# A change to a kernel

A Trainium2 kernel in raw Bass. Each change is traced through the code before it is run; then its result is given, and at the end why.

## The inputs

From the reference program:

~~~python
kernel_name = 'mk_seq_preln_d2_jaxref_r4_cd4da0'
~~~

The reference program's inputs, by name, type and shape:

~~~text
L0_attn_x: float32 [8, 1024, 256]
L0_attn_w_qkv: float32 [768, 256]
L0_attn_w_o: float32 [256, 256]
L0_attn_ln1_g: float32 [256]
L0_attn_ln1_b: float32 [256]
L0_attn_ln2_g: float32 [256]
L0_attn_ln2_b: float32 [256]
L0_attn_mlp_w1: float32 [1024, 256]
L0_attn_mlp_b1: float32 [1024]
L0_attn_mlp_w2: float32 [256, 1024]
L0_attn_mlp_b2: float32 [256]
L0_ffn_W_r: float32 [256, 256]
L0_ffn_W_k: float32 [256, 256]
L0_ffn_W_v: float32 [256, 256]
L0_ffn_mu_r: float32 [256]
L0_ffn_mu_k: float32 [256]
L1_attn_in_proj_w: float32 [1024, 256]
L1_attn_conv_w: float32 [512, 1, 4]
L1_attn_x_proj_w: float32 [96, 512]
L1_attn_dt_proj_w: float32 [512, 64]
L1_attn_dt_proj_b: float32 [512]
L1_attn_A_log: float32 [512, 16]
L1_attn_D: float32 [512]
L1_attn_out_proj_w: float32 [256, 512]
L1_ffn_Wr: float32 [256, 8]
L1_ffn_br: float32 [8]
L1_ffn_W1: float32 [8, 256, 1024]
L1_ffn_b1: float32 [8, 1024]
L1_ffn_W2: float32 [8, 1024, 256]
L1_ffn_b2: float32 [8, 256]
~~~

## The kernel

This version passes the check below. Parts that the changes do not touch are left out, as marked.

~~~python
from contextlib import ExitStack
import concourse.bass as bass
from concourse import mybir
ALU = mybir.AluOpType
ACT = mybir.ActivationFunctionType
AX = mybir.AxisListType
F32 = mybir.dt.float32
BF16 = mybir.dt.bfloat16
U32 = mybir.dt.uint32
P = 128
CREDIT = 4
class Flag:
# ... lines 13 to 16 left out
    def value(self, place, at):
        part, k = place
# ... lines 19 to 26 left out
def but(n, flag):
    return flag, n
class Queue:
# ... lines 30 to 34 left out
    def wait(self, *flags):
        part = self.program.part
        for f in flags:
            f, back = f if isinstance(f, tuple) else (f, 0)
            self.items[part].append(("wait", f, (part, f.count[part] - back)))
    def do(self, fn, signal=None, apart=False):
        part = self.program.part
        if apart and self.items[part] and self.items[part][-1][0] == "wait":
            self.items[part].append(("hold", None, None))
        self.items[part].append(("do", fn, signal))
        if signal is not None:
            signal.count[part] += 1
# ... lines 47 to 63 left out
        self.part = "prologue"
# ... lines 65 to 78 left out
        for _ in short:
            pass
def build_block_stack(nc, d):
    BATCH, SEQ, D = d["x"].shape
    KD = D // P
    GT = 4
    G = GT * P
    GROUPS = SEQ // G
    HEADS, HD = 16, 16
    WINDOW = 128
    FF = d["mlp_w1T"].shape[1]
    KF = FF // P
    ED = d["out_wT"].shape[0]
    KE = ED // P
    NS = d["A_log"].shape[1]
    RANK = d["dt_wT"].shape[0]
    TAPS = d["conv_w"].shape[1]
    EXPERTS, _, MFF = d["W1"].shape
    KM = MFF // P
    EPS = 1e-5
    MASKED = -1e30
    QSCALE = float(HD) ** -0.5
    PAIRS = HEADS // 2
# ... lines 102 to 107 stand in the diff
        def sb(name, shape, dt=F32):
            return ctx.enter_context(nc.sbuf_tensor(name, shape, dt))
        def flag(name, step=1):
            f = Flag(nc, ctx, name, step)
# ... lines 112 to 114 left out
        banks = [ctx.enter_context(nc.psum_tensor(f"bank{i}", [P, 512], F32)) for i in range(8)]
        filled = [flag(f"filled{i}") for i in range(8)]
        drained = [flag(f"drained{i}") for i in range(8)]
        w_qkv = sb("w_qkv", [P, KD, 3 * D])
        w_o = sb("w_o", [P, KD, D])
        w_1 = sb("w_1", [P, KD, FF])
# ... lines 121 to 133 left out
        a_neg = sb("a_neg", [P, KE, NS])
        b2_rows = sb("b2_rows", [P, D])
        ident = sb("ident", [P, P])
# ... lines 137 to 141 left out
        spare = sb("spare", [P, 4])
        col = {}
        at_col = 0
        for name, n in (("ln1_g", KD), ("ln1_b", KD), ("ln2_g", KD), ("ln2_b", KD), ("mlp_b1", KF),
                        ("mu_r", KD), ("mu_k", KD), ("dt_b", KE), ("D", KE),
                        ("even", 1), ("odd", 1)):
            col[name] = vecs[:, at_col:at_col + n]
            at_col += n
        assert at_col <= 64
        x_in = sb("x_in", [P, GT, D])
        y = sb("y", [P, GT, D])
        z = sb("z", [P, GT, D])
        x1 = sb("x1", [P, GROUPS, GT, D])
        stats = sb("stats", [P, GT, 6])
        mean_var = sb("mean_var", [P, GT, 2])
        rstd = sb("rstd", [P, GT])
# ... lines 158 to 173 stand in the diff
        xp_tail = sb("xp_tail", [P, KE, TAPS - 1])
        zs = sb("zs", [P, KE, G])
        xc = sb("xc", [P, KE, G])
        dbc = sb("dbc", [RANK + 2 * NS, G])
        delta = sb("delta", [P, KE, G])
        u = sb("u", [P, KE, G])
        state = sb("state", [P, NS, KE])
        region_s = sb("region_s", [P, 4 * KE * H])
        bx = region_s[:, 0:2 * KE * H].rearrange("p (r e t) -> p r e t", r=2, e=KE)
# ... lines 183 to 188 stand in the diff
        mean = sb("mean", [P, KD])
        scores = sb("scores", [1, 8])
        top = sb("top", [1, 8])
        top_i = sb("top_i", [1, 8], U32)
        e_b1 = sb("e_b1", [P, KM])
        e_b2 = sb("e_b2", [1, D])
        c_dram = nc.dram_tensor("c_rows_dram", (NS, G), F32, kind="Internal").ap()
# ... lines 196 to 201 left out
        x_landed = flag("x_landed", 16)
        c_stored = flag("c_stored", 16)
        c_landed = [flag(f"c_landed{i}", 16) for i in range(2)]
        w_picked = flag("w_picked", 16)
# ... lines 206 to 217 stand in the diff
        x_view = d["x"].rearrange("b (g t p) c -> (b g) p t c", g=GROUPS, p=P)
        out_view = d["out"].rearrange("b (g t p) c -> (b g) p t c", g=GROUPS, p=P)
        def flat(ap):
            return ap.rearrange("p t c -> p (t c)")
        def normalize(src, dst, ready, free=()):
            dve.wait(ready, f["ln_stats"], f["ln_rstd"])
            for t in range(GT):
                dve.do(lambda e, at, t=t: e.bn_stats(stats[:, t, :], src[:, t, :]),
                       signal=f["ln_stats"] if t == GT - 1 else None)
            dve.wait(f["ln_stats"])
            for t in range(GT):
                dve.do(lambda e, at, t=t: e.bn_aggr(mean_var[:, t, :], stats[:, t, :]), apart=True,
                       signal=f["ln_stats"] if t == GT - 1 else None)
            pool.wait(f["ln_stats"], f["ln_out"])
            pool.do(lambda e, at: e.tensor_scalar(rstd[:, :], mean_var[:, :, 1], EPS, None, ALU.add),
                    apart=True, signal=f["ln_rstd"])
            pool.wait(f["ln_rstd"])
            pool.do(lambda e, at: e.tensor_tensor(rstd[:, :], rstd[:, :], power[:, :], ALU.pow),
                    signal=f["ln_rstd"])
            dve.wait(f["ln_rstd"], *filled[0:4], *free)
# ... lines 238 to 241 left out
        def transposed(src, pair, evacuate):
            pe.wait(f["ln_out"])
            for c in range(KD):
                bank = pair[c]
                pe.wait(drained[bank])
                for t in range(GT):
                    pe.do(lambda e, at, t=t, c=c, bank=bank: e.transpose(
                        banks[bank][:, t * P:(t + 1) * P], src[:, t, c * P:(c + 1) * P], ident[:, :]),
                        signal=filled[bank] if t == GT - 1 else None)
            for c in range(KD):
                act.wait(filled[pair[c]])
                act.do(evacuate(c, banks[pair[c]]), signal=drained[pair[c]])
        def product_T(bank, lhsT, rhs, parts, rows=P):
            pe.wait(drained[bank])
            for i in range(parts):
                pe.do(lambda e, at, i=i: e.matmul(banks[bank][0:rows, :], lhsT(i), rhs(i),
                                                  start=(i == 0), stop=(i == parts - 1)),
                      signal=filled[bank] if i == parts - 1 else None)
        def product_rows(bank, n, srcT, weight, parts, bias=None):
            pe.wait(drained[bank])
            for j in range(2):
                t = 2 * n + j
                for i in range(parts):
                    pe.do(lambda e, at, i=i, j=j, t=t: e.matmul(
                        banks[bank][:, j * D:(j + 1) * D], srcT(i, slice(t * P, (t + 1) * P)), weight(i),
                        start=(i == 0), stop=(i == parts - 1 and bias is None)),
                        signal=filled[bank] if (j == 1 and i == parts - 1 and bias is None) else None)
                if bias is not None:
                    pe.do(lambda e, at, j=j: e.matmul(
                        banks[bank][:, j * D:(j + 1) * D], ones_row[:, :], bias, start=False, stop=True),
# ... lines 272 to 278 stand in the diff
            yield 6
            normalize(y, z, f["ln_out"], [f["x2_ready"]])
            yield 6
# ... lines 282 to 295 stand in the diff
                bank = (2, 3, 0, 1)[m]
                product_T(bank, lambda i, m=m: w_qkv[:, i, m * P:(m + 1) * P],
                          lambda i: nT[:, i, 1:1 + G], KD)
                if m < KD:
                    act.wait(filled[bank], f["mix_used"], f["moe_used"])
                    for par, keep in enumerate(("even", "odd")):
                        act.do(lambda e, at, m=m, bank=bank, par=par, keep=keep: e.activation(
                            q_par[:, par, m, :], banks[bank][:, :], ACT.Copy, scale=col[keep]),
                            signal=drained[bank] if par else None)
                else:
                    dve.wait(filled[bank], f["carry_in"])
                    dve.do(lambda e, at, m=m, bank=bank: e.tensor_copy(
                        kT[:, m - KD, WINDOW:WINDOW + G], banks[bank][:, :]), signal=drained[bank])
                yield 1
            for n in range(GT // 2):
                bank = 2 + n
# ... lines 312 to 330 stand in the diff
                k, q = divmod(p, 4)
                rows = slice(32 * q, 32 * q + 32)
                mask = band_first if (g == 0 and c == 0) else band
                pe.wait(drained[bank])
# ... lines 335 to 337 left out
                for par in range(2):
                    pe.do(lambda e, at, par=par: e.matmul(
                        banks[bank][:, 256 * par:256 * par + 256],
                        q_par[rows, par, k, c * P:(c + 1) * P], kT[rows, k, c * P:(c + 2) * P],
                        start=False, stop=(par == 1), skip_group_check=True),
                        signal=filled[bank] if par == 1 else None)
                dve.wait(filled[bank])
# ... lines 345 to 409 stand in the diff
                dve.wait(filled[bank], f["ln_out"])
                dve.do(lambda e, at, n=n, bank=bank: e.tensor_tensor(
                    tiles(y, n), banks[bank][:, :], tiles(y, n), ALU.add), signal=drained[bank])
            yield 3
            dve.wait(drained[0], drained[1])
            pool.wait(drained[0], drained[1], f["x3_ready"])
            pool.do(lambda e, at: e.tensor_tensor(x1[:, g, :, :], x_in[:, :, :], y[:, :, :], ALU.add),
                    signal=f["base_sum"])
            if prefetch is not None:
                sp.wait(f["base_sum"])
                sp.do(lambda e, at: e.dma_start(
                    x_in[:, :, :], x_view[bass.ds(at["round"] * GROUPS + prefetch, 1)].rearrange(
                        "o p t c -> (o p) t c")), signal=x_landed)
            pool.wait(f["base_sum"])
            pool.do(lambda e, at: e.tensor_tensor(
                x1[:, g, :, :], x1[:, g, :, :],
                b2_rows[:, :].rearrange("p (o c) -> p o c", o=1).broadcast_to([P, GT, D]), ALU.add),
                signal=f["base_ready"])
            normalize(y, z, drained[1])
            yield 8
            transposed(z, (0, 1), lambda c, bank: lambda e, at: e.activation(
                nT[:, c, 1:1 + G], bank[:, :], ACT.Identity, bias=col["ln2_b"][:, c:c + 1],
                scale=col["ln2_g"][:, c:c + 1]))
            yield 4
            pe.wait(drained[0], drained[1], w_back)
            for m in range(KF):
# ... lines 436 to 442 stand in the diff
                if m % 4 == 3:
                    yield 4
            pe.wait(*drained[0:4])
            for n in range(GT // 2):
                bank = n
                product_rows(bank, n, lambda i, t: hT[:, i, t], lambda i: w_2[:, i, :], KF)
                dve.wait(filled[bank], f["base_ready"])
                dve.do(lambda e, at, n=n, bank=bank: e.tensor_tensor(
                    tiles(x1[:, g, :, :], n), banks[bank][:, :], tiles(x1[:, g, :, :], n), ALU.add),
                    signal=drained[bank])
                yield 3.5
            pe.do(lambda e, at: e.nop(), signal=f["mlp_used"])
            normalize(x1[:, g, :, :], z, drained[1])
            dve.wait(f["diff_ready"], f["mix_ready"])
            if g == 0:
                dve.do(lambda e, at: e.memset(nT[:, :, 0:1], 0.0), signal=f["front_zero"])
            else:
                dve.do(lambda e, at: e.tensor_copy(nT[:, :, 0:1], last_n[:, :, :]), signal=f["front_zero"])
            yield 7
            transposed(z, (0, 1), lambda c, bank: lambda e, at: e.activation(
                nT[:, c, 1:1 + G], bank[:, :], ACT.Copy))
            pool.wait(drained[0], drained[1], f["front_zero"], f["mlp_used"])
            pool.do(lambda e, at: e.tensor_tensor(diff, nT[:, :, 1:1 + G], nT[:, :, 0:G], ALU.subtract),
                    signal=f["diff_ready"])
            dve.wait(f["diff_ready"], f["mlp_used"])
            if g == 0:
                dve.do(lambda e, at: e.tensor_copy(last_n[:, :, :], nT[:, :, G:G + 1]))
# ... lines 470 to 475 left out
            pe.wait(but(2, f["mix_ready"]))
            for m in range(KD):
                bank = 2 + m
                product_T(bank, lambda i, m=m: w_k[:, i, m * P:(m + 1) * P],
                          lambda i: mixT[:, 1, i, :], KD)
                act.wait(filled[bank])
                act.do(lambda e, at, m=m, bank=bank: e.activation(
                    aT[:, m, :], banks[bank][:, :], ACT.Relu), signal=drained[bank])
                pool.wait(drained[bank])
                pool.do(lambda e, at, m=m: e.tensor_tensor(aT[:, m, :], aT[:, m, :], aT[:, m, :], ALU.mult),
                        signal=f["k_sq"])
            yield 2
            pe.wait(f["mix_ready"])
            for n in range(GT // 2):
                bank = n
                product_rows(bank, n, lambda i, t: mixT[:, 0, i, t], lambda i: w_r[:, i, :], KD)
                act.wait(filled[bank])
                act.do(lambda e, at, n=n, bank=bank: e.activation(
                    tiles(z, n), banks[bank][:, :], ACT.Tanh, scale=0.5), signal=drained[bank])
            pe.do(lambda e, at: e.nop(), signal=f["mix_used"])
            yield 2
            pe.wait(f["k_sq"])
            for n in range(GT // 2):
                bank = 2 + n
                product_rows(bank, n, lambda i, t: aT[:, i, t], lambda i: w_v[:, i, :], KD)
                dve.wait(filled[bank], drained[0], drained[1])
                dve.do(lambda e, at, n=n, bank=bank: e.scalar_tensor_tensor(
                    out=tiles(z, n), in0=tiles(z, n), scalar=1.0, in1=banks[bank][:, :],
                    op0=ALU.add, op1=ALU.mult), signal=drained[bank])
            for n in range(GT // 2):
                dve.wait(drained[2 + n])
                dve.do(lambda e, at, n=n: e.scalar_tensor_tensor(
                    out=tiles(x1[:, g, :, :], n), in0=tiles(z, n), scalar=0.5,
                    in1=tiles(x1[:, g, :, :], n), op0=ALU.mult, op1=ALU.add), signal=f["x2_ready"])
            pe.do(lambda e, at: e.nop(), signal=f["keys_used"])
            yield 3
        def middle(g):
            normalize(x1[:, g, :, :], z, f["x2_ready"])
            transposed(z, (0, 1), lambda c, bank: lambda e, at: e.activation(
                nT[:, c, 1:1 + G], bank[:, :], ACT.Copy))
            dve.wait(f["xp_used"], f["hc_used"], f["tail_ready"], f["hc_ready"])
            if g == 0:
# ... lines 518 to 522 left out
            for m in range(KE):
# ... lines 524 to 526 left out
                dve.wait(filled[bank], f["hc_ready"])
                dve.do(lambda e, at, m=m, bank=bank: e.tensor_copy(
                    xpT[:, m, TAPS - 1:TAPS - 1 + G], banks[bank][:, :]), signal=drained[bank])
            for m in range(KE):
                bank = (6, 7, 0, 1)[m]
                product_T(bank, lambda i, m=m: w_in[:, i, ED + m * P:ED + (m + 1) * P],
                          lambda i: nT[:, i, 1:1 + G], KD)
                act.wait(filled[bank], f["yg_ready"])
                act.do(lambda e, at, m=m, bank=bank: e.activation(
                    zs[:, m, :], banks[bank][:, :], ACT.Silu), signal=drained[bank])
            for m in range(KE):
                bank = 2 + m
                pe.wait(f["xp_ready"], drained[bank])
                product_T(bank, lambda i, m=m: conv_diag[:, m, i, :],
                          lambda i, m=m: xpT[:, m, i:i + G], TAPS)
                act.wait(filled[bank])
                act.do(lambda e, at, m=m, bank=bank: e.activation(
                    xc[:, m, :], banks[bank][:, :], ACT.Silu), signal=drained[bank])
            pe.do(lambda e, at: e.nop(), signal=f["xp_used"])
            if g == 0:
                pool.wait(f["xp_used"])
                pool.do(lambda e, at: e.tensor_copy(xp_tail[:, :, :], xpT[:, :, G:G + TAPS - 1]),
                        apart=True, signal=f["tail_ready"])
            pe.wait(drained[2], drained[3], drained[4], drained[5])
            product_T(6, lambda i: w_x[:, i, :], lambda i: xc[:, i, :], KE, rows=RANK + 2 * NS)
            act.wait(filled[6], c_stored)
            act.do(lambda e, at: e.activation(dbc[:, :], banks[6][0:RANK + 2 * NS, :], ACT.Copy),
                   signal=drained[6])
            sp.wait(drained[6], *c_landed)
            sp.do(lambda e, at: e.dma_start(c_dram, dbc[RANK + NS:RANK + 2 * NS, :]), signal=c_stored)
            sp.wait(c_stored)
            load_c(0)
            pe.wait(drained[6])
            for m in range(KE):
                bank = 2 + m
                product_T(bank, lambda i, m=m: w_dt[:, m * P:(m + 1) * P], lambda i: dbc[0:RANK, :], 1)
                dve.wait(filled[bank], f["yg_used"])
# ... lines 564 to 572 left out
            for m in range(KE):
                bank = 2 + m
                dve.wait(but(KE - 1 - m, f["sp_ln"]))
                dve.do(lambda e, at, m=m, bank=bank: e.scalar_tensor_tensor(
                    out=delta[:, m, :], in0=banks[bank][:, :], scalar=col["dt_b"][:, m:m + 1],
                    in1=delta[:, m, :], op0=ALU.add, op1=ALU.max), signal=drained[bank])
            for m in range(KE):
                dve.wait(drained[2 + m])
                dve.do(lambda e, at, m=m: e.tensor_tensor(
                    u[:, m, :], delta[:, m, :], xc[:, m, :], ALU.mult), signal=f["u_ready"])
        def load_c(block):
            half, n0 = divmod(block, NS // CB)
            sp.wait(f["hc_ready"])
            sp.do(lambda e, at: e.dma_start(
                c_rows[:, block % 2, :, :],
# ... lines 588 to 669 stand in the diff
                bank = n
                product_rows(bank, n, lambda i, t: delta[:, i, t], lambda i: w_out[:, i, :], KE)
                dve.wait(filled[bank], out_stored)
                dve.do(lambda e, at, n=n, bank=bank: e.tensor_tensor(
                    tiles(x3[:, g, :, :], n), banks[bank][:, :], tiles(x1[:, g, :, :], n), ALU.add),
                    signal=drained[bank])
            pe.do(lambda e, at: e.nop(), signal=f["yg_used"])
            dve.wait(drained[0], drained[1])
            dve.do(lambda e, at: e.memset(spare[:, 2:3], 0.0), signal=f["x3_ready"])
            normalize(x3[:, g, :, :], z, f["x3_ready"])
            act.wait(f["mean_sum"])
            transposed(z, (2, 3), lambda c, bank: lambda e, at: e.activation(
                y4T[:, c, g * G:(g + 1) * G], bank[:, :], ACT.Copy, accum_out=sums[:, g, c:c + 1]))
        def route():
            dve.wait(drained[2], drained[3])
            dve.do(lambda e, at: e.tensor_tensor(mean[:, :], sums[:, 0, :], sums[:, 1, :], ALU.add),
                   signal=f["mean_sum"])
            dve.wait(f["mean_sum"])
            dve.do(lambda e, at: e.tensor_scalar(mean[:, :], mean[:, :], 1.0 / SEQ, None, ALU.mult),
                   signal=f["mean_ready"])
            pe.wait(f["mean_ready"], drained[0])
            for k in range(KD):
# ... lines 692 to 695 left out
            dve.wait(filled[0], f["pick_ready"])
# ... lines 697 to 702 left out
            sp.wait(f["pick_ready"], f["mlp_used"], f["moe_used"])
# ... lines 704 to 714 left out
        def expert(more):
            pe.wait(w_picked, *drained)
            for g in range(GROUPS):
                for m in range(KM):
                    bank = 2 + m % 6
                    product_T(bank, lambda i, m=m: w_1[:, i, m * P:(m + 1) * P],
                              lambda i, g=g: y4T[:, i, g * G:(g + 1) * G], KD)
                    act.wait(filled[bank], f["moe_used"], w_picked, f["mix_used"])
                    act.do(lambda e, at, m=m, bank=bank: e.activation(
                        hT[:, m, :], banks[bank][:, :], ACT.Relu, bias=e_b1[:, m:m + 1]),
                        signal=drained[bank])
                pe.wait(*drained)
                for n in range(GT // 2):
                    bank = n
                    product_rows(bank, n, lambda i, t: hT[:, i, t], lambda i: w_2[:, i, :], KM,
                                 bias=e_b2[:, :])
                    dve.wait(filled[bank], f["x3_ready"])
                    dve.do(lambda e, at, g=g, n=n, bank=bank: e.tensor_tensor(
                        tiles(x3[:, g, :, :], n), banks[bank][:, :], tiles(x3[:, g, :, :], n), ALU.add),
                        signal=drained[bank])
                pe.do(lambda e, at: e.nop(), signal=f["moe_used"])
                sp.wait(drained[0], drained[1])
                sp.do(lambda e, at, g=g: e.dma_start(
                    out_view[bass.ds(at["round"] * GROUPS + g, 1)].rearrange("o p t c -> (o p) t c"),
                    x3[:, g, :, :]), signal=out_stored)
            if more:
                sp.wait(f["moe_used"])
# ... lines 742 to 747 left out
        def alone(stream):
            for _ in stream:
                pass
        pg.part = "prologue"
# ... lines 752 to 754 left out
        for part, last in (("body", False), ("epilogue", True)):
# ... lines 756 to 798 left out
        def _(e):
# ... lines 800 to 804 left out
            run(e, sp)
            e.wait_ge(out_stored.sem, out_stored.step * (CREDIT + BATCH * GROUPS))
        @block.gpsimd
# ... lines 808 to 814 stand in the diff
            e.memset(kT[:, :, :], 0.0).then_inc(s_chain, 1)
            e.wait_ge(s_chain, 3)
            e.affine_select(out=ident[:, :], in_=ident[:, :], compare_op=ALU.not_equal, fill=1.0, base=0,
# ... lines 818 to 823 left out
            e.tensor_copy(ident_bf[:, :], ident[:, :])
# ... lines 825 to 830 left out
        def _(e):
            e.memset(col["even"], 0.0).then_inc(s_dve, 1)
# ... lines 833 to 838 left out
            e.tensor_scalar(col["odd"], col["even"], -1.0, QSCALE, ALU.mult, ALU.add).then_inc(s_dve, 1)
# ... lines 840 to 849 left out
        def _(e):
            e.wait_ge(s_w, 16 * len(WEIGHTS))
            e.activation(a_neg[:, :, :], a_neg[:, :, :], ACT.Exp).then_inc(s_act, 1)
            e.wait_ge(s_act, 1)
            e.activation(a_neg[:, :, :], a_neg[:, :, :], ACT.Copy, scale=-1.0).then_inc(s_act, 1)
# ... lines 855 to 857 left out
        def _(e):
# ... lines 859 to 897 left out
~~~

## The check

Each version is built for the chip and then run in the instruction-level simulator with its race detector on. The run must end, and the outputs must be finite and agree with the reference within bounds. A version can fail by a data race, a semaphore race, a deadlock, NaN or inf, wrong values, a read of memory that it has not written, or a refusal by the build. The simulator fills memory that was never written with NaN and refuses most reads of bytes that still belong to an earlier tile.

## Change 1, to the kernel above

~~~diff
--- before.py
+++ after.py
@@ -102,6 +102,7 @@
     H = G // 2
     CB = 4
     RING, LAG = 4, 2
+    ATT = 2.2
     FRONT_US, SCAN_US = 150.0, 96.0
     assert WINDOW == P and SEQ % G == 0 and HD == 16
     with ExitStack() as ctx:
@@ -158,16 +159,15 @@
         nT = sb("nT", [P, KD, 1 + G])
         last_n = sb("last_n", [P, KD, 1])
         kT = sb("kT", [P, KD, WINDOW + G])
-        v_pad = sb("v_pad", [P, 1 + GT, PAIRS, 2, 2, HD])
+        v_rows = sb("v_rows", [P, 1 + GT, D])
         neg_max = sb("neg_max", [P, HEADS])
-        den = sb("den", [P, HEADS])
+        den = sb("den", [P, 2, HEADS])
         rden = sb("rden", [P, HEADS])
         aT = sb("aT", [P, KD, G])
         probT = sb("probT", [P, 2, 2, 2 * P])
-        region_f = sb("region_f", [P, 5120])
+        region_f = sb("region_f", [P, KF * G])
         q_par = region_f[:, 0:4 * G].rearrange("p (a k t) -> p a k t", a=2, k=KD)
         prob = region_f[:, 4 * G:4 * G + 2048].rearrange("p (r a k) -> p r a k", r=RING, a=2)
-        dgs = region_f[:, 4 * G + 2048:4 * G + 3072].rearrange("p (r a k) -> p r a k", r=RING, a=2)
         hT = region_f[:, 0:KF * G].rearrange("p (f t) -> p f t", t=G)
         mixT = region_f[:, 0:4 * G].rearrange("p (a k t) -> p a k t", a=2, k=KD)
         diff = region_f[:, 4 * G:6 * G].rearrange("p (k t) -> p k t", k=KD)
@@ -183,6 +183,7 @@
         hc = region_s[:, 2 * KE * H:4 * KE * H].rearrange("p (r e t) -> p r e t", r=2, e=KE)
         xpT = region_s[:, 0:KE * (TAPS - 1 + G)].rearrange("p (e t) -> p e t", e=KE)
         c_rows = sb("c_rows", [P, 2, CB, H])
+        decay = sb("decay", [P, RING, 2, H])
         x3 = sb("x3", [P, GROUPS, GT, D])
         y4T = sb("y4T", [P, KD, SEQ])
         sums = sb("sums", [P, GROUPS, KD])
@@ -206,12 +207,12 @@
         w_back = flag("w_back", 16)
         out_stored = flag("out_stored", 16)
         f = {n: flag(n) for n in (
-            "ln_stats", "ln_rstd", "ln_out", "carry_in", "q_ready", "kv_ready", "keys_used",
-            "neg_max_ready", "rden_ready", "diag_ready", "turned", "probT_ready", "probT_used",
+            "ln_stats", "ln_rstd", "ln_out", "carry_in", "keys_used",
+            "neg_max_ready", "rden_ready", "probT_used",
             "aT_ready", "y1_ready", "base_sum", "base_ready", "mlp_used", "x1_ready",
             "last_ready", "front_zero", "diff_ready", "mix_ready", "mix_used", "k_sq", "gated", "x2_ready",
             "xp_ready", "xp_used", "tail_ready", "xc_ready", "sp_in", "sp_exp", "sp_ln", "u_ready",
-            "bx_ready", "h_ready", "hc_ready", "hc_used", "state_ready", "yd_ready", "yg_ready", "yg_used",
+            "bx_ready", "decay_ready", "h_ready", "hc_ready", "hc_used", "state_ready", "yd_ready", "yg_ready", "yg_used",
             "x3_ready", "mean_sum", "mean_ready", "max_ready", "pick_ready", "moe_used", "out_ready")}
         pg = Program([ctx.enter_context(nc.semaphore(f"held{n}")) for n in range(5)])
         pe, act, dve, pool, sp = pg.pe, pg.act, pg.dve, pg.pool, pg.sp
@@ -272,7 +273,7 @@
                         signal=filled[bank] if j == 1 else None)
         def tiles(t, n):
             return flat(t[:, 2 * n:2 * n + 2, :])
-        ROWS_B, DECAY, Y = 4, 5, (6, 7)
+        ROWS_B, Y = (4, 5), (6, 7)
         def front(s, g, prefetch):
             normalize(x_in, y, x_landed, [f["base_ready"]])
             dve.wait(f["ln_out"])
@@ -282,14 +283,13 @@
             transposed(z, (0, 1), lambda c, bank: lambda e, at: e.activation(
                 nT[:, c, 1:1 + G], bank[:, :], ACT.Identity, bias=col["ln1_b"][:, c:c + 1],
                 scale=col["ln1_g"][:, c:c + 1]))
-            pool.wait(f["keys_used"], f["kv_ready"])
+            pool.wait(f["keys_used"], drained[3])
             if g == 0:
                 pool.do(lambda e, at: e.memset(kT[:, :, 0:WINDOW], 0.0), apart=True)
-                pool.do(lambda e, at: e.memset(v_pad[:, 0, :, :, :, :], 0.0), signal=f["carry_in"])
+                pool.do(lambda e, at: e.memset(v_rows[:, 0, :], 0.0), signal=f["carry_in"])
             else:
                 pool.do(lambda e, at: e.tensor_copy(kT[:, :, 0:WINDOW], kT[:, :, G:G + WINDOW]), apart=True)
-                pool.do(lambda e, at: e.tensor_copy(v_pad[:, 0, :, :, :, :], v_pad[:, GT, :, :, :, :]),
-                        signal=f["carry_in"])
+                pool.do(lambda e, at: e.tensor_copy(v_rows[:, 0, :], v_rows[:, GT, :]), signal=f["carry_in"])
             yield 4
             pe.wait(drained[0], drained[1])
             for m in range(2 * KD):
@@ -312,19 +312,11 @@
                 product_rows(bank, n, lambda i, t: nT[:, i, 1 + t.start:1 + t.stop],
                              lambda i: w_qkv[:, i, 2 * D:3 * D], KD)
                 dve.wait(filled[bank], f["carry_in"])
-                for j in range(2):
-                    for par in range(2):
-                        dve.do(lambda e, at, n=n, j=j, par=par, bank=bank: e.tensor_copy(
-                            v_pad[:, 1 + 2 * n + j, :, par, par, :],
-                            banks[bank][:, j * D:(j + 1) * D].rearrange(
-                                "p (a b d) -> p a b d", b=2, d=HD)[:, :, par, :]),
-                            signal=(drained[bank] if n < GT // 2 - 1 else f["kv_ready"])
-                            if (j == 1 and par == 1) else None)
+                dve.do(lambda e, at, n=n, bank=bank: e.tensor_copy(
+                    flat(v_rows[:, 1 + 2 * n:3 + 2 * n, :]), banks[bank][:, :]), signal=drained[bank])
                 yield 1.5
-            dve.wait(f["kv_ready"])
-            dve.do(lambda e, at: e.memset(spare[:, 0:1], 0.0), signal=drained[3])
             work = [(c, p) for c in range(GT) for p in range(PAIRS)]
-            pe.wait(f["kv_ready"], drained[0], drained[1], drained[2], drained[3])
+            pe.wait(*drained[0:4])
             def scores_of(n):
                 c, p = work[n]
                 bank, r = n % 2, n % RING
@@ -345,65 +337,73 @@
                 dve.do(lambda e, at: e.tensor_reduce(
                     neg_max[:, 2 * p:2 * p + 2], banks[bank][:, :].rearrange("p (a k) -> p a k", a=2),
                     AX.X, ALU.max, negate=True), signal=f["neg_max_ready"])
-                act.wait(f["neg_max_ready"], but(RING - LAG - 1, drained[2]))
+                act.wait(f["neg_max_ready"], but(RING - LAG, filled[2]))
                 for par in range(2):
                     h = 2 * p + par
                     act.do(lambda e, at, par=par, h=h: e.activation(
                         prob[:, r, par, :], banks[bank][:, 256 * par:256 * par + 256], ACT.Exp,
-                        bias=neg_max[:, h:h + 1], accum_out=den[:, h:h + 1]),
+                        bias=neg_max[:, h:h + 1], accum_out=den[:, c % 2, h:h + 1]),
                         signal=drained[bank] if par else None)
-                dve.wait(drained[bank])
-                dve.do(lambda e, at: e.reciprocal(rden[:, 2 * p:2 * p + 2], den[:, 2 * p:2 * p + 2]),
-                       signal=f["rden_ready"])
-                pool.wait(f["rden_ready"], but(RING - LAG - 1, drained[2]))
-                pool.do(lambda e, at: e.tensor_tensor(
-                    dgs[:, r, :, :],
-                    ident[:, :].rearrange("p (o k) -> p o k", o=1).broadcast_to([P, 2, P]),
-                    rden[:, 2 * p:2 * p + 2].rearrange("p (a o) -> p a o", o=1).broadcast_to([P, 2, P]),
-                    ALU.mult), signal=f["diag_ready"])
-            def turn(n, ahead):
+            def turn(n):
                 bank, r = 2, n % RING
-                pe.wait(drained[bank], but(ahead, f["diag_ready"]))
+                pe.wait(drained[bank], drained[n % 2])
                 for par in range(2):
                     for half in range(2):
-                        pe.do(lambda e, at, par=par, half=half: e.matmul(
+                        pe.do(lambda e, at, par=par, half=half: e.transpose(
                             banks[bank][:, (2 * par + half) * P:(2 * par + half + 1) * P],
-                            prob[:, r, par, half * P:(half + 1) * P], dgs[:, r, par, :],
-                            start=True, stop=True), signal=filled[bank] if par and half else None)
-                act.wait(filled[bank], but(1, f["probT_used"]) if n else f["probT_used"])
+                            prob[:, r, par, half * P:(half + 1) * P], ident[:, :]),
+                            signal=filled[bank] if par and half else None)
+                act.wait(filled[bank], f["probT_used"])
                 act.do(lambda e, at: e.activation(
                     flat(probT[:, n % 2, :, :]), banks[bank][:, :], ACT.Copy), signal=drained[bank])
             def values_of(n):
                 c, p = work[n]
                 bank = 3
-                k, q = divmod(p, 4)
                 if p == 0:
                     pe.wait(drained[bank])
                 pe.wait(drained[2])
                 for i, (par, half) in enumerate(((0, 0), (0, 1), (1, 0), (1, 1))):
+                    h = 2 * p + par
                     last = filled[bank] if p == PAIRS - 1 else f["probT_used"]
-                    pe.do(lambda e, at, i=i, par=par, half=half: e.matmul(
-                        banks[bank][32 * q:32 * q + 32, k * P:(k + 1) * P],
-                        v_pad[:, c + half, p, par, :, :].rearrange("p b d -> p (b d)"),
+                    pe.do(lambda e, at, par=par, half=half, h=h: e.matmul(
+                        banks[bank][:, h * HD:(h + 1) * HD],
                         probT[:, n % 2, par, half * P:(half + 1) * P],
-                        start=(i == 0), stop=(i == 3)), signal=last if i == 3 else None)
+                        v_rows[:, c + half, h * HD:(h + 1) * HD],
+                        start=(half == 0), stop=(half == 1)), signal=last if i == 3 else None)
                 if p == PAIRS - 1:
-                    act.wait(filled[bank], f["k_sq"])
-                    act.do(lambda e, at: e.activation(
-                        aT[:, :, c * P:(c + 1) * P],
-                        banks[bank][:, 0:KD * P].rearrange("p (k t) -> p k t", k=KD), ACT.Copy),
-                        signal=drained[bank])
-                    pe.wait(drained[bank])
                     pe.do(lambda e, at: e.nop(), signal=f["probT_used"])
-            for n in range(len(work) + LAG + 1):
+                    dve.wait(filled[bank], filled[2])
+                    dve.do(lambda e, at: e.reciprocal(rden[:, :], den[:, c % 2, :]), signal=f["rden_ready"])
+                    dve.wait(f["rden_ready"])
+                    dve.do(lambda e, at: e.tensor_tensor(
+                        z[:, c % 2, :].rearrange("p (h k) -> p h k", k=HD),
+                        banks[bank][:, 0:D].rearrange("p (h k) -> p h k", k=HD),
+                        rden[:, :].rearrange("p (h o) -> p h o", o=1).broadcast_to([P, HEADS, HD]),
+                        ALU.mult), signal=drained[bank])
+            def turn_out(c):
+                bank = 2
+                pe.wait(drained[bank], drained[3])
+                for k in range(KD):
+                    pe.do(lambda e, at, k=k: e.transpose(
+                        banks[bank][:, k * P:(k + 1) * P], z[:, c % 2, k * P:(k + 1) * P], ident[:, :]),
+                        signal=filled[bank] if k == KD - 1 else None)
+                act.wait(filled[bank], f["k_sq"])
+                act.do(lambda e, at: e.activation(
+                    aT[:, :, c * P:(c + 1) * P],
+                    banks[bank][:, 0:KD * P].rearrange("p (k t) -> p k t", k=KD), ACT.Copy),
+                    signal=drained[bank])
+            for n in range(len(work) + LAG + 2):
+                if LAG + 1 <= n <= len(work) + LAG:
+                    values_of(n - LAG - 1)
+                if n > LAG + 1 and (n - LAG - 1) % PAIRS == 0:
+                    turn_out((n - LAG - 1) // PAIRS - 1)
+                if LAG <= n < len(work) + LAG:
+                    turn(n - LAG)
                 if n < len(work):
                     scores_of(n)
-                if LAG <= n < len(work) + LAG:
-                    turn(n - LAG, min(LAG, len(work) - 1 - (n - LAG)))
-                if n >= LAG + 1:
-                    values_of(n - LAG - 1)
-                yield 2.2
+                yield ATT
             pe.do(lambda e, at: e.nop(), signal=f["keys_used"])
+            pe.wait(drained[2])
             for n in range(GT // 2):
                 bank = n
                 product_rows(bank, n, lambda i, t: aT[:, i, t], lambda i: w_o[:, i, :], KD)
@@ -436,7 +436,7 @@
                 bank = (2, 3, 0, 1)[m % 4]
                 product_T(bank, lambda i, m=m: w_1[:, i, m * P:(m + 1) * P],
                           lambda i: nT[:, i, 1:1 + G], KD)
-                act.wait(filled[bank], f["keys_used"], f["diag_ready"])
+                act.wait(filled[bank], f["keys_used"])
                 act.do(lambda e, at, m=m, bank=bank: e.activation(
                     hT[:, m, :], banks[bank][:, :], ACT.Gelu, bias=col["mlp_b1"][:, m:m + 1]),
                     signal=drained[bank])
@@ -588,82 +588,108 @@
                 c_dram[n0 * CB:(n0 + 1) * CB, half * H:(half + 1) * H].rearrange(
                     "(o n) t -> o n t", o=1).broadcast_to([P, CB, H])), signal=c_landed[block % 2])
         def scan(g):
-            steps = [(half, n) for half in range(2) for n in range(NS)]
+            steps = [(half, n, part) for half in range(2) for n in range(NS) for part in range(2)]
+            def place(k):
+                half, n, part = steps[k]
+                return half, n, part, slice(2 * part, 2 * part + 2), slice(half * H, (half + 1) * H)
             def rows_b(i):
-                half, n = steps[i]
+                half, n, _, _, ts = place(2 * i)
+                bank = ROWS_B[i % 2]
                 sel = ident[RANK:RANK + 2 * NS, RANK + n:RANK + n + 1].broadcast_to([2 * NS, P])
-                pe.wait(drained[ROWS_B])
-                pe.do(lambda e, at: e.matmul(banks[ROWS_B][:, 0:H], sel,
-                                             dbc[RANK:RANK + 2 * NS, half * H:(half + 1) * H],
-                                             start=True, stop=True), signal=filled[ROWS_B])
-            def times_b(i, part, behind):
-                half, n = steps[i]
-                es = slice(2 * part, 2 * part + 2)
-                dve.wait(filled[ROWS_B], f["u_ready"], but(behind, f["hc_ready"]), but(1, f["state_ready"]),
-                         f["xp_used"], f["tail_ready"])
+                pe.wait(drained[bank])
+                pe.do(lambda e, at: e.matmul(banks[bank][:, 0:H], sel, dbc[RANK:RANK + 2 * NS, ts],
+                                             start=True, stop=True), signal=filled[bank])
+            def times_b(k):
+                half, n, part, es, ts = place(k)
+                bank = ROWS_B[k // 2 % 2]
+                dve.wait(filled[bank], f["u_ready"], but(2 if k > 1 else 0, f["hc_ready"]),
+                         but(1 if k > 1 else 0, f["state_ready"]), f["xp_used"], f["tail_ready"])
                 dve.do(lambda e, at: e.tensor_tensor(
-                    bx[:, i % 2, es, :], u[:, es, half * H:(half + 1) * H],
-                    banks[ROWS_B][:, 0:H].rearrange("p (o t) -> p o t", o=1).broadcast_to([P, 2, H]),
-                    ALU.mult), signal=drained[ROWS_B] if part else f["bx_ready"])
+                    bx[:, k // 2 % 2, es, :], u[:, es, ts],
+                    banks[bank][:, 0:H].rearrange("p (o t) -> p o t", o=1).broadcast_to([P, 2, H]),
+                    ALU.mult), signal=drained[bank] if part else f["bx_ready"])
+            def decays(k):
+                half, n, part, es, ts = place(k)
+                act.wait(f["u_ready"], but(1 if k > 3 else 0, f["h_ready"]))
+                for j in range(2):
+                    act.do(lambda e, at, j=j: e.activation(
+                        decay[:, k % RING, j, :], delta[:, 2 * part + j, ts], ACT.Exp,
+                        scale=a_neg[:, 2 * part + j, n:n + 1]), signal=f["decay_ready"] if j else None)
+            def run_h(k):
+                half, n, part, es, ts = place(k)
+                first = g == 0 and half == 0
+                dve.wait(but(min(2, len(steps) - 1 - k), f["decay_ready"]), but(1, f["state_ready"]))
+                if part == 0 or k == len(steps) - 1:
+                    dve.wait(f["bx_ready"], drained[ROWS_B[0]], drained[ROWS_B[1]])
+                for j in range(2):
+                    m = 2 * part + j
+                    dve.do(lambda e, at, j=j, m=m: e.tensor_tensor_scan(
+                        bx[:, k // 2 % 2, m, :], decay[:, k % RING, j, :], bx[:, k // 2 % 2, m, :],
+                        0.0 if first else state[:, n, m:m + 1], ALU.mult, ALU.add),
+                        signal=f["h_ready"] if j else None)
+            def times_c(k):
+                half, n, part, es, ts = place(k)
+                i = k // 2
+                pool.wait(f["h_ready"], but(2, f["hc_used"]), c_landed[i // CB % 2])
+                pool.do(lambda e, at: e.tensor_tensor(
+                    hc[:, i % 2, es, :], bx[:, i % 2, es, :],
+                    c_rows[:, (i // CB) % 2, i % CB:i % CB + 1, :].broadcast_to([P, 2, H]), ALU.mult),
+                    signal=f["hc_ready"])
+            def keep_state(k):
+                half, n, part, es, ts = place(k)
+                if not (g == GROUPS - 1 and half == 1):
+                    act.wait(f["h_ready"])
+                    act.do(lambda e, at: e.activation(
+                        state[:, n, es], bx[:, k // 2 % 2, es, H - 1], ACT.Copy), signal=f["state_ready"])
+            def sum_n(k):
+                half, n, part, es, ts = place(k)
+                bank = Y[part]
+                if n == 0:
+                    pe.wait(drained[bank])
+                pe.wait(f["hc_ready"])
+                pe.do(lambda e, at: e.matmul(
+                    banks[bank][:, :], ident[:, :], flat(hc[:, k // 2 % 2, es, :]),
+                    start=(n == 0), stop=(n == NS - 1)),
+                    signal=filled[bank] if n == NS - 1 else f["hc_used"])
+                if n == NS - 1:
+                    pe.do(lambda e, at: e.nop(), signal=f["hc_used"])
+            def gate(half):
+                ts = slice(half * H, (half + 1) * H)
+                for m in range(KE):
+                    bank, j = Y[m // 2], m % 2
+                    dve.wait(filled[bank])
+                    dve.do(lambda e, at, m=m, bank=bank, j=j: e.scalar_tensor_tensor(
+                        out=xc[:, m, ts], in0=xc[:, m, ts], scalar=col["D"][:, m:m + 1],
+                        in1=banks[bank][:, j * H:(j + 1) * H], op0=ALU.mult, op1=ALU.add),
+                        signal=drained[bank] if j else None)
+                dve.wait(drained[Y[0]], drained[Y[1]], f["decay_ready"])
+                dve.do(lambda e, at: e.tensor_tensor(
+                    delta[:, :, ts], xc[:, :, ts], zs[:, :, ts], ALU.mult), signal=f["yg_ready"])
             pe.wait(drained[6])
-            rows_b(0)
-            times_b(0, 0, 0)
-            times_b(0, 1, 0)
-            rows_b(1)
-            for i, (half, n) in enumerate(steps):
-                if i % CB == 0 and i // CB + 1 < 2 * NS // CB:
-                    load_c(i // CB + 1)
-                for part in range(2):
-                    es = slice(2 * part, 2 * part + 2)
-                    act.wait(drained[DECAY], f["u_ready"])
-                    for j in range(2):
-                        act.do(lambda e, at, j=j, half=half, n=n, part=part: e.activation(
-                            banks[DECAY][:, j * H:(j + 1) * H],
-                            delta[:, 2 * part + j, half * H:(half + 1) * H], ACT.Exp,
-                            scale=a_neg[:, 2 * part + j, n:n + 1]), signal=filled[DECAY] if j else None)
-                    dve.wait(filled[DECAY], drained[ROWS_B] if i == 0 else but(0, f["bx_ready"]))
-                    for j in range(2):
-                        m = 2 * part + j
-                        first = g == 0 and half == 0
-                        dve.do(lambda e, at, j=j, m=m, n=n, i=i, first=first: e.tensor_tensor_scan(
-                            bx[:, i % 2, m, :], banks[DECAY][:, j * H:(j + 1) * H], bx[:, i % 2, m, :],
-                            0.0 if first else state[:, n, m:m + 1], ALU.mult, ALU.add),
-                            signal=drained[DECAY] if j else None)
-                    pool.wait(drained[DECAY], but(3, f["hc_used"]), c_landed[i // CB % 2])
-                    pool.do(lambda e, at, i=i, es=es: e.tensor_tensor(
-                        hc[:, i % 2, es, :], bx[:, i % 2, es, :],
-                        c_rows[:, (i // CB) % 2, i % CB:i % CB + 1, :].broadcast_to([P, 2, H]), ALU.mult),
-                        signal=f["hc_ready"])
-                    if n == 0:
-                        pe.wait(drained[Y[part]])
-                    pe.wait(f["hc_ready"])
-                    pe.do(lambda e, at, i=i, es=es, n=n, part=part: e.matmul(
-                        banks[Y[part]][:, :], ident[:, :], flat(hc[:, i % 2, es, :]),
-                        start=(n == 0), stop=(n == NS - 1)),
-                        signal=filled[Y[part]] if n == NS - 1 else f["hc_used"])
-                    if n == NS - 1:
-                        pe.do(lambda e, at: e.nop(), signal=f["hc_used"])
-                    if not (g == 1 and half == 1):
-                        act.wait(drained[DECAY])
-                        act.do(lambda e, at, i=i, n=n, es=es: e.activation(
-                            state[:, n, es], bx[:, i % 2, es, H - 1], ACT.Copy), signal=f["state_ready"])
-                    if i + 1 < len(steps):
-                        times_b(i + 1, part, 2)
-                        if part and i + 2 < len(steps):
-                            rows_b(i + 2)
-                if n == NS - 1:
-                    for m in range(KE):
-                        bank, j = Y[m // 2], m % 2
-                        dve.wait(filled[bank])
-                        dve.do(lambda e, at, m=m, bank=bank, j=j, half=half: e.scalar_tensor_tensor(
-                            out=xc[:, m, half * H:(half + 1) * H], in0=xc[:, m, half * H:(half + 1) * H],
-                            scalar=col["D"][:, m:m + 1], in1=banks[bank][:, j * H:(j + 1) * H],
-                            op0=ALU.mult, op1=ALU.add), signal=drained[bank] if j else None)
-                    dve.wait(drained[Y[0]], drained[Y[1]], filled[DECAY])
-                    dve.do(lambda e, at, half=half: e.tensor_tensor(
-                        delta[:, :, half * H:(half + 1) * H], xc[:, :, half * H:(half + 1) * H],
-                        zs[:, :, half * H:(half + 1) * H], ALU.mult), signal=f["yg_ready"])
-                yield 3.0
+            for i in range(2):
+                rows_b(i)
+            for k in range(2):
+                decays(k)
+            times_b(0)
+            for k in range(len(steps) + 1):
+                if k < len(steps):
+                    if k % (2 * CB) == 0 and k // (2 * CB) + 1 < 2 * NS // CB:
+                        load_c(k // (2 * CB) + 1)
+                    if k + 2 < len(steps):
+                        decays(k + 2)
+                    if k + 1 < len(steps):
+                        times_b(k + 1)
+                    run_h(k)
+                if k:
+                    sum_n(k - 1)
+                    keep_state(k - 1)
+                if k < len(steps):
+                    times_c(k)
+                    if k % 2 == 0 and k and k // 2 + 1 < 2 * NS:
+                        rows_b(k // 2 + 1)
+                if k and k % (2 * NS) == 0:
+                    gate(k // (2 * NS) - 1)
+                yield 1.5
         def back(g):
             pe.wait(f["yg_ready"])
             for n in range(GT // 2):
@@ -808,7 +834,7 @@
         def _(e):
             e.memset(ident[:, :], 0.0).then_inc(s_chain, 1)
             e.memset(band[:, :, :, :], 0.0).then_inc(s_chain, 1)
-            e.memset(v_pad[:, :, :, :, :, :], 0.0)
+            e.memset(v_rows[:, :, :], 0.0)
             e.memset(spare[:, :], 0.0)
             e.memset(ones_row[:, :], 1.0)
             e.memset(power[:, :], -0.5)
~~~

### Trace

1. Hunks in order.
   - Constants: `ATT` is added.
   - Buffers: `v_pad` becomes `v_rows`, `den` gets two slots, `region_f` becomes `KF * G`, `dgs` goes, and `decay` [P, 4, 2, H] arrives.
   - Flags: several go, and `decay_ready` is added. `ROWS_B` becomes banks 4 and 5.
   - Front: the carry-in copy uses `v_rows`, and V is evacuated by one copy signalling `drained[bank]`.
   - Attention: plain transposes in bank 2, rows-by-head output in bank 3, a multiply by `rden` into `z`, and a new `turn_out` through bank 2.
   - MLP: the wait on `diag_ready` is dropped.
   - Scan: software pipelined over `k = (half, n, part)`, with `decay` in SBUF.
   - Start-up: the memset is on `v_rows`.

2. Wait semantics. `wait` stores `f.count[part] - back` at trace time. Every wait names increments already traced, so trace order is a valid serial order, and the printed new waits cannot form a cycle. The open question is whether each wait is strong enough.

3. Space. D = HEADS*HD = 256 (`z` is split into 16 heads of 16), so KD = 2, G = 512, H = 256. `v_rows` saves 10240 - 5120 = 5120 bytes, `decay` costs 8192, and `den` costs 64. `region_f` must hold `4 * G + 2048` = 4096 words for `prob`, which needs KF at least 8. With KF = 8 it saves 4096 bytes, and the net is -960.

4. V path. `product_rows` fills 2 x 256 columns, and `flat(v_rows[:, 1 + 2 * n:3 + 2 * n, :])` takes 512 words. Block `c + half` holds previous keys for half 0 and own keys for half 1. The carry copy waits for `drained[3]` and `keys_used`, which cover the last writer and readers.

5. Does `turn` read finished `prob`? In iteration n the order is values_of(n-3), turn_out, turn(n-2), scores_of(n). `drained[n % 2]` in turn(n-2) names the exp of step n-2. Slot reuse: scores_of(n) waits for `but(2, filled[2])`. Without turn_out this is turn(n-4), the last reader of slot n%4. With turn_out in between it is the same or later. That holds.

6. `probT`: turn(n-2) makes ACT wait for `filled[2]`, whose transposes follow values_of(n-3) on TensorE. The bare `nop` signalling `probT_used` is a sequencer instruction, and the Trainium skill's PSUM page says its increment is no completion signal. The `filled[2]` wait carries the order anyway, since that page says matmuls complete in program order.

7. Bank 3. Each head opens with `start=(half == 0)` and closes before the next head opens. Clearing the bank's bits keeps the data, and half 1 adds where its own bits are set. No other open group shares the bank. The multiply has one PSUM input.

8. `den` and `z`. The reciprocal for chunk c is traced at n = 8c+10 and waits for `filled[2]` = turn(8c+7), which waited for the last exp. Chunk c+2 rewrites `den` only after a later DVE `neg_max_ready`. turn_out(c) runs at n = 8c+11 with `drained[3]` = chunk c's multiply. The last trip is n = 35, c = 3. `pe.wait(drained[2])` then covers `aT` before the `w_o` product.

9. Scan start. Traced: rows_b(0), rows_b(1), decays(0), decays(1), times_b(0). At k=0: load_c(1), decays(2), times_b(1), run_h(0), times_c(0). At k=1: decays(3), times_b(2), run_h(1), sum_n(0), keep_state(0), times_c(1). At k=2: rows_b(2) comes last, in bank 4, waiting for times_b(1)'s drain. times_b(4) at k=3 sees its fill.

10. `decay` ring. decays(k) is traced at iteration k-2, when `h_ready` has reached run_h(k-3); minus one gives run_h(k-4), the reader of that slot. run_h(k) takes `but(2, decay_ready)` = decays(k), and the last trips use `min(2, len(steps) - 1 - k)`. The ring is ordered.

11. `hc` and `c_rows`. times_c(k) waits for sum_n(k-3) or later, enough for slot reuse at k-4. load_c waits for every traced `hc_ready`. The gate waits for all traced decays before rewriting `delta`.

12. Is `bx` free when times_b(k) rewrites it? The old occupant is k-4, read by times_c(k-4) and keep_state(k-4). times_b(k) is traced at iteration k-1. `hc_ready` has then reached k-2, minus two gives k-4: good. `state_ready` has reached keep_state(k-3), minus one gives keep_state(k-4): good, while one increment arrives per step.

13. The increments stop for `g == GROUPS - 1 and half == 1`. Taking NS = 16 as the example (the same place exists for any NS), keep_state(31) is the last one, traced at iteration 32. Let T be the count at the start of that scan; keep_state(31) is increment T+32.
    - times_b(34), iteration 33: waits T+31 = keep_state(30); it needs keep_state(30). Fine.
    - times_b(35), iteration 34: the count is still T+32, so it waits T+31 = keep_state(30). It needs keep_state(31), because 35//2%2 = 1, part 1 is the same `bx` slot as 31//2%2 = 1, part 1.

14. Does another path order keep_state(31) before times_b(35)? The ACT order is decays(34), keep_state(31), decays(35), decays(36). DVE needs to have waited for something at or after keep_state(31).
    - gate(0) at k=32 waits for `decay_ready` at its traced total, decays(34), which is before keep_state(31).
    - run_h(33) waits for decays(35) minus two = decays(33), and for `state_ready` T+31.
    - run_h(34) comes after times_b(35) on DVE.
    - PE's sum_n, rows_b(17) and Pool's times_c(31) wait for DVE, Pool, PE or DMA, never for keep_state(31).

    No scan wait closes it. ACT reads `bx[:, 1, 2:4, H - 1]` while DVE may write `bx[:, 1, 2:4, :]`.

15. Did the old code have another cover? Its wait also named keep 30 there, but one DECAY bank made every DVE scan wait for the newest `filled[DECAY]`, queued on ACT behind the keep. The lookahead of two removes that cover. Front work interleaved with the scan could supply one; the schedule lines are left out, but the epilogue has no next round to overlap with its last scan.

16. Forecast. Attention traces clean, no wait forms a cycle, and no value error appears. The one fault found is the unordered read and write of `bx` at step 35 of the last group's scan. Its timing distance is large, so values would likely stay right, but a detector that goes by the required semaphore value should report a data race. A detector that credits increments already landed could miss it.

Verdict before the run: it fails with a data race (chance of passing: 42 in 100).

### Result

The version failed with a data race.

~~~text
RaceCondition: Single-core race (core 0)
WRITE(region_s) without proper synchronization with prior op READ(region_s) which is Activation instruction #5110, but this WRITE is only synchronized with Activation instructions through #5109.
Prior Instruction I-8902 : ACT Activation wait:S[h_ready]>=997 out=[dt.float32@state_set+62:[[64, 128], [1, 2]]] in=[dt.float32@region_s_set+1791:[[4096, 128], [256, 2]], 0, 1, 0] func=ActivationFunctionType.Copy  update:S[state_ready]++1
Current Instruction I-5883 : DVE TensorTensor wait:S[hc_ready]>=996 out=[dt.float32@region_s_set+1536:[[4096, 128], [1, 512]]] in=[dt.float32@u_set+1280:[[2048, 128], [512, 2], [1, 256]], dt.float32@bank5_set:[[512, 128], [0, 2], [1, 256]]] op=AluOpType.mult  update:S[drained5]++1
~~~

## Trying a fix

Steps 13 and 14 found it. The READ into `state_set+62` (n = 15, columns 2 and 3) from `region_s_set+1791` is `keep_state(31)`; the WRITE at `region_s_set+1536`, reading `bank5` and `u_set+1280`, is `times_b(35)`. ACT is covered only through #5109, one short of #5110.

~~~diff
--- before.py
+++ after.py
@@ -604,5 +604,6 @@
                 bank = ROWS_B[k // 2 % 2]
                 dve.wait(filled[bank], f["u_ready"], but(2 if k > 1 else 0, f["hc_ready"]),
-                         but(1 if k > 1 else 0, f["state_ready"]), f["xp_used"], f["tail_ready"])
+                         but(1 if k > 1 and (g < GROUPS - 1 or k < 2 * NS + 3) else 0, f["state_ready"]),
+                         f["xp_used"], f["tail_ready"])
                 dve.do(lambda e, at: e.tensor_tensor(
                     bx[:, k // 2 % 2, es, :], u[:, es, ts],
~~~

From `times_b(35)` on, in the last group, the wait names `keep_state(31)`, the final increment of that scan. It is traced at iteration 32, before iteration 34, so no cycle arises. Other steps keep their old lookahead, and `run_h` reads state kept 32 steps earlier, so its `but(1, ...)` together with the new wait of `times_b`, which DVE passes before `run_h(63)`, suffices. No memory or counts change. The remaining risk is a second race that this first report hid, in attention or between scan and left-out lines. Chance of passing: 82 in 100.

The patched version failed with a semaphore race.

~~~text
SemaphoreRace: PE (I-13660) increments semaphore 163:hc_used from 1026 to 1027 and is not ordered after Pool (I-1964)'s wait for it >= 1025, which can be met by PE (I-13655) (incremented it to 1025) and also by this update: on hardware the wait may pass after either.
~~~

### A second try, on top of the first

The first fault is gone: the run passes `keep_state(31)` and reaches the end of the last scan, where a fault that the race hid shows. Each scan adds 64 to `hc_used`; with `CREDIT` the base is 964. So 1025 is `sum_n(60)`'s matmul, 1027 the `nop` of `sum_n(62)`, and the Pool wait is `times_c(63)`, traced after 1027 with `but(2, ...)`. The `nop` is a sequencer instruction. Its PE queue waited for `times_c(62)`, which covers `hc_used` only through `sum_n(59)`. It is therefore ordered neither after the wait nor after increment 1025. The change's `but(2, ...)` in place of 3 exposed it. The repair needs completed matmuls before the `nop`: waiting for its own `filled[bank]` and the earlier `hc_used` supplies that in both halves and parts.

~~~diff
--- before.py
+++ after.py
@@ -654,4 +654,5 @@
                     signal=filled[bank] if n == NS - 1 else f["hc_used"])
                 if n == NS - 1:
+                    pe.wait(filled[bank], f["hc_used"])
                     pe.do(lambda e, at: e.nop(), signal=f["hc_used"])
             def gate(half):
~~~

The `nop` now follows the completion of its own matmul and every earlier `hc_used` increment, 1025 and 1026 included, so it cannot stand in for one that `times_c(63)` counts. Both waits name increments traced before them, so no cycle forms. Counts and space are unchanged. The remaining risk is small: a further hidden race in the last gate, `back` or `expert`, since the run had already passed nearly all scans. Chance of passing: 86 in 100.

The patched version passed the check.

The run confirms both waits together; the patched version was not run on a chip. The patch cures the second fault: `filled[bank]` alone already follows the earlier matmuls, so the added `hc_used` wait is likely redundant. PE gives up running ahead at four `nop`s per scan. "with `CREDIT` the base is 964" rests on left-out lines of `Flag`, though it fits the first message's counts. That `but(2, ...)` "exposed it" was not tested alone. The `nop` that signals `probT_used` has the same form, and no report named it.

## Why change 1 failed

A wait does not by itself order an increment after the count it names; which count that is follows from `wait` in the code. Before the change, `filled[DECAY]`, which ACT queued behind the state copy, protected `bx`. On a chip nothing orders the two engines either, and the Trainium skill's architecture overview calls such access a real hazard. Wrong values are possible there, though the DVE work between makes them unlikely; not run.

The second fault has its own rule. A wait for at least a count can be met by an increment it did not count where, as here, that increment is ordered neither after the wait nor after the increments counted. The Trainium skill's PSUM page says that the sequencer holds a `nop` only until earlier instructions are dispatched, so its increment can come before those of matmuls still in flight. The old wait, `but(3, f["hc_used"])`, counted one increment fewer, but the same wait one step earlier, which the `nop` follows, also covered one fewer. By the printed waits the old `nop` also followed the fill of `rows_b(31)`, queued on PE behind the matmul that is now `sum_n(59)`, the last increment that the old wait counted, so the old `nop` was ordered after all that the old wait counted.

The trace in hindsight. The forecast was right. Steps 13 and 14 decided it and hold: `keep_state(31)` is increment T+32, `times_b(35)` waits for T+31, and no other wait covers the gap. The result bears out the example NS = 16 and the race being reported. The remark in step 15 that the epilogue has no next round to overlap rested on left-out schedule lines; the message shows that nothing covered the pair in the sixteenth scan. The hedge in step 16 that a detector crediting landed increments "could miss it" was a guess, and this detector did report it. That values would likely stay right remains not run.

Step 16's "The one fault found" was one of two. Step 11 judged the `hc_used` wait by slot reuse alone and did not ask which increments could meet it, although step 6 had stated the rule on a bare `nop`. The first race stopped the run before the second fault could show.

To carry over. When a wait counts back a fixed number from the latest increment and some iterations skip the increment, recount the wait in the first trips after the increments stop. When software pipelining removes a single-buffer handshake, check which other reads that handshake was ordering. When a bare `nop` increments a counter that matmuls also increment, check that it cannot stand in for one of theirs.
